# Causal attention multiplied by a SiLU feed-forward branch, plus residual

A Trainium2 kernel in raw Bass, and a series of changes to it. Each change is traced through the code, then its result is given.

The kernel runs eight batches of 512 tokens through layer normalisation, rotary causal attention and a gated feed-forward branch, whose SiLU output multiplies the attention projection before the residual is added. One Python function, `plan`, lists work items in a fixed order. The tensor, scalar, vector and gpsimd engines each walk that same list, with a prologue, a device loop over batch pairs and an epilogue. For each pair of heads, the `A` chunks fill `ps_a` and give row maxima, the `B` chunks fill `ps_b`, Exp writes `probs`, and gpsimd applies the causal mask; for every two pairs, `PV` accumulates four key tiles into `ps_o`. Only counted semaphores order the engines: `need` waits for a total that grows by a fixed amount per batch.

## The inputs

The reference program's inputs, by name, type and shape:

~~~text
L0_attn_x: float32 [8, 512, 256]
L0_attn_wq: float32 [256, 256]
L0_attn_bq: float32 [256]
L0_attn_wk: float32 [256, 256]
L0_attn_bk: float32 [256]
L0_attn_wv: float32 [256, 256]
L0_attn_bv: float32 [256]
L0_attn_wo: float32 [256, 256]
L0_attn_bo: float32 [256]
L0_ffn_w_gate: int32 [768, 256]
L0_ffn_w_up: int32 [768, 256]
L0_ffn_w_down: int32 [256, 768]
~~~

## The kernel

This version passes the check below.

~~~python
from contextlib import ExitStack
import numpy as np
import concourse.bass as bass
from concourse import mybir
ALU = mybir.AluOpType
ACT = mybir.ActivationFunctionType
AX = mybir.AxisListType
F32 = mybir.dt.float32
F32R = mybir.dt.float32r
I32 = mybir.dt.int32
BF16 = mybir.dt.bfloat16
P = 128
BATCH, SEQ, DM = 8, 512, 256
HEADS, HD = 16, 16
HID = 768
TT = SEQ // P
KT = DM // P
HT = HID // P
PAIRS = HEADS // 2
GROUPS = HEADS // 4
ST = 4 * HD
VW = HD + 1
CHUNKS = 6
SLOTS = 5
QSCALE = float(HD) ** -0.5
WSCALE = 1.0 / 127.0
EPS = 1e-5
NEG = -1e9 / QSCALE
C_ID, C_MASK, C_COS, C_SIN = 0, P, P + SEQ, P + SEQ + TT * HD
C_ALL = C_SIN + TT * HD
def shape_constants():
    inv_freq = (np.float32(1.0) / np.float32(10000.0) ** (np.arange(0, HD, 2, dtype=np.float32) / np.float32(HD)))
    freqs = np.arange(SEQ, dtype=np.float32)[:, None] * inv_freq.astype(np.float32)[None, :]
    cos, sin = np.cos(freqs), np.sin(freqs)
    cos2 = np.repeat(cos, 2, axis=1)
    sin2 = np.stack([-sin, sin], axis=-1).reshape(SEQ, HD)
    by_tile = lambda t: t.reshape(TT, P, HD).transpose(1, 0, 2).reshape(P, TT * HD)
    mask = np.zeros((P, SEQ), np.float32)
    mask[:, SEQ - P:] = np.where(np.arange(P)[None, :] > np.arange(P)[:, None], NEG, 0.0)
    return np.concatenate([np.eye(P, dtype=np.float32), mask, by_tile(cos2), by_tile(sin2)], axis=1).astype(np.float32)
B_PARTS = [[(h, kt, col) for kt, col in part] for part in ([(0, 0)], [(1, 0), (3, 384)], [(2, 0)]) for h in range(2)]
A_PARTS = [[(h, TT - 1 - kt, col) for h, kt, col in part] for part in B_PARTS]
WIDTH = [SEQ, SEQ, SEQ, SEQ, SEQ // 2, SEQ // 2]
def slot_of(c):
    return (c, 0) if c < 4 else (4, (c - 4) * (SEQ // 2))
P_AT = [[next((slot_of(c)[0], slot_of(c)[1] + col) for c, parts in enumerate(B_PARTS) for hh, k, col in parts
              if (hh, k) == (h, kt)) for h in range(2)] for kt in range(TT)]
PV_ORDER = [0, 1, 3, 2]
WORK = {"T2": ("act", "q_st2_ready"), "T1q": ("act", "q_st_ready"), "T1k": ("act", "k_st_ready"),
        "XT": ("act", "xt_ready"), "QK": ("dve", "qk_ready"), "V": ("dve", "v_ready"), "ON": ("dve", "attn_ready"),
        "AT": ("act", "at_ready"), "OP": ("dve", "prod_ready"), "FT": ("dve", "res_ready"), "G": ("act", "gated"),
        "U": ("dve", "hid_ready"), "DN": ("act", "silu_ready"), "WT": ("act", "wt_ready")}
WT_USES = 11
def plan(b):
    if b < 0:
        items = [("WQ", 0, 0), ("LN", 0, 0)] + [("XT", 0, k) for k in range(KT)]
        for tt in range(TT):
            items += [("QK", 0, tt), ("V", 0, tt), ("ROPE", 0, tt)]
        items += [("WT", 0, i) for i in range(WT_USES)] + [("FLAG", 0, 0)]
        items += [("HI", 0, n) for n in range(3)] + [("LO", 0, 0), ("LO", 0, 1)]
        items += [("T1q", 0, 0), ("T1k", 0, 0), ("G", 0, 0), ("U", 0, 0), ("T1q", 0, 1), ("T1k", 0, 1)]
        for c in range(CHUNKS):
            items += [("A", 0, c)] + ([("G", 0, c + 1), ("U", 0, c + 1), ("HL", 0, c)] if c + 1 < HT else [])
        items += [("MX", 0, 0), ("HL", 0, HT - 1), ("DN", 0, 0)]
        return items
    has_next, has_prev = b + 1 < BATCH, b > 0
    nb, pb = b + 1, b - 1
    ffn = lambda j: [("G", nb, j), ("U", nb, j)] + ([("HL", nb, j - 1)] if j else [])
    fill = {
        0: ([("LN", nb, 0)] if has_next else []) + [("DN", b, 1)],
        1: ([("XT", nb, 0), ("XT", nb, 1), ("QK", nb, 0), ("V", nb, 0), ("ROPE", nb, 0)] if has_next else [])
        + ([("ON", pb, 3)] if has_prev else [])
        + ([("QK", nb, 1), ("V", nb, 1), ("ROPE", nb, 1)] if has_next else []),
        2: ([("AT", pb, 0), ("AT", pb, 1)] if has_prev else [])
        + ([("QK", nb, 2), ("V", nb, 2), ("ROPE", nb, 2)] if has_next else []),
        3: ([("QK", nb, 3), ("V", nb, 3), ("ROPE", nb, 3)] if has_next else [])
        + ([("OP", pb, 0), ("OP", pb, 1)] if has_prev else []) + [("ON", b, 0)],
        4: ([("FT", pb, 0), ("FT", pb, 1)] if has_prev else []) + (ffn(0) if has_next else []),
        5: [("ON", b, 1)] + (ffn(1) + ffn(2) if has_next else []),
        6: (ffn(3) + ffn(4)) if has_next else [],
        7: [("ON", b, 2)] + (ffn(5) + [("HL", nb, 5), ("DN", nb, 0)] if has_next else []),
    }
    ahead = lambda kind, s: [(kind, b + s // PAIRS, s % PAIRS)] if s < PAIRS or has_next else []
    items = []
    for s in range(PAIRS):
        a = [[("A", b + (s + 1) // PAIRS, ((s + 1) % PAIRS) * CHUNKS + c)] if s + 1 < PAIRS or has_next else []
             for c in range(CHUNKS)]
        pv = [("PV", b if s else pb, (s // 2 - 1) % GROUPS)] if s % 2 == 0 and (s or has_prev) else []
        B = [[("B", b, s * CHUNKS + c)] for c in range(CHUNKS)]
        spine = [[("T2", b, s)] + ahead("LO", s + 2), a[0] + a[1], ahead("T1q", s + 2), a[2], pv, a[3],
                 ahead("T1k", s + 2), a[4], a[5] + ahead("MX", s + 1), B[0], B[1], B[2], B[3], B[4],
                 B[5] + ahead("HI", s + 3)]
        f, slots = fill[s], [1, 3, 5, 7, 8, 10, 11, 12, 13]
        at = 0
        for k, part in enumerate(spine):
            items += part
            if k in slots:
                upto = len(f) * (slots.index(k) + 1) // len(slots)
                items += f[at:upto]
                at = upto
    return items
def epilogue_plan():
    b = BATCH - 1
    return [("PV", b, 3), ("ON", b, 3), ("AT", b, 0), ("AT", b, 1), ("OP", b, 0), ("OP", b, 1), ("FT", b, 0), ("FT", b, 1)]
class Bank:
    def __init__(self):
        self.of, full, kinds, seen = {}, {"act": 0, "dve": 0}, {}, []
        for segment in [plan(b) for b in range(-1, BATCH)] + [epilogue_plan()]:
            for item in segment:
                if item[0] in WORK:
                    kind, first = item[0], WORK[item[0]][0]
                    full[first] += 1
                    kinds[kind] = kinds.get(kind, 0) + 1
                    self.of[item] = (len(seen) % 2, full[first], seen[-2] if len(seen) > 1 else None)
                    seen.append((kind, kinds[kind]))
        middle = [i[0] for i in plan(2) if i[0] in WORK]
        self.full_per = {e: sum(WORK[k][0] == e for k in middle) for e in full}
        self.kind_per = {k: middle.count(k) for k in WORK}
def build(nc, x, wq, bq, wk, bk, wv, bv, wo, bo, w_gate, w_up, w_down, consts, out):
    with ExitStack() as ctx:
        def sb(name, shape, dt):
            return ctx.enter_context(nc.sbuf_tensor(name, shape, dt))
        def sem(name):
            return ctx.enter_context(nc.semaphore(name))
        cst = sb("cst", [P, C_ALL], F32)
        ident = cst[:, C_ID:C_ID + P]
        bias3 = sb("bias3", [P, 3 * DM], F32)
        bo_col = sb("bo_col", [P, KT], F32)
        w3_hi = sb("w3_hi", [P, KT, 3 * DM], F32R)
        w3_lo = sb("w3_lo", [P, KT, 3 * DM], F32R)
        wo_hi = sb("wo_hi", [P, KT, DM], F32R)
        wo_lo = sb("wo_lo", [P, KT, DM], F32R)
        wgu_hi = sb("wgu_hi", [P, 2, KT, HID], F32R)
        wgu_lo = sb("wgu_lo", [P, 2, KT, HID], F32R)
        wd_hi = sb("wd_hi", [P, HT, DM], F32R)
        wd_lo = sb("wd_lo", [P, HT, DM], F32R)
        xn = sb("xn", [P, TT, DM], F32)
        stats = sb("stats", [P, TT, 6], F32)
        mean_var = sb("mean_var", [P, TT, 2], F32)
        rstd = sb("rstd", [P, TT], F32)
        minus_half = sb("minus_half", [P, TT], F32)
        xt_hi = sb("xt_hi", [P, KT, SEQ], F32R)
        xt_lo = sb("xt_lo", [P, KT, SEQ], F32R)
        qk_raw = sb("qk_raw", [P, 2, 2 * DM], F32)
        rope_b = sb("rope_b", [P, 2 * DM], F32)
        rot = sb("rot", [P, 2, TT, 2 * DM], F32)
        vals = sb("vals", [P, 2, TT, 288], F32)
        q_nat = sb("q_nat", [P, 4, TT, 2, ST], F32)
        k_nat = sb("k_nat", [P, 2, TT, 2, ST], F32)
        q_st = sb("q_st", [P, 2, SEQ], F32R)
        q_st2 = sb("q_st2", [P, 2, SEQ], F32R)
        k_st = sb("k_st", [P, 4, SEQ], F32R)
        row_max = sb("row_max", [P, 2, TT, 2], F32)
        masked = sb("masked", [P, 2, SEQ], BF16)
        probs = sb("probs", [P, 2 * SLOTS, SEQ], F32)
        o_t = sb("o_t", [P, SEQ], F32)
        inv_sum = sb("inv_sum", [P, TT, 4], F32)
        attn = sb("attn", [P, TT, DM], F32)
        at_hi = sb("at_hi", [P, KT, SEQ], F32R)
        at_lo = sb("at_lo", [P, KT, SEQ], F32R)
        hid = sb("hid", [P, 2, SEQ], F32)
        h_hi = sb("h_hi", [P, HT, SEQ], F32R)
        h_lo = sb("h_lo", [P, HT, SEQ], F32R)
        gate = sb("gate", [P, 2, KT, SEQ], F32)
        res = sb("res", [P, TT, DM], F32)
        lo_sq = sb("lo_sq", [P, 12], F32)
        flag_i = sb("flag_i", [P, 1], I32)
        w3_raw = rot[:, 0, :, :].rearrange("p t c -> p (t c)")[:, 0:KT * 3 * DM].rearrange("p (k c) -> p k c", k=KT)
        wo_raw = rot[:, 1, :, :].rearrange("p t c -> p (t c)")[:, 0:KT * DM].rearrange("p (k c) -> p k c", k=KT)
        w_nat = probs[:, 0:9, :].rearrange("p (w a) c -> p w (a c)", w=3)
        ps_a = [ctx.enter_context(nc.psum_tensor(f"ps_a{i}", [P, SEQ], F32)) for i in range(2)]
        ps_b = [ctx.enter_context(nc.psum_tensor(f"ps_b{i}", [P, SEQ], F32)) for i in range(3)]
        ps_o = ctx.enter_context(nc.psum_tensor("ps_o", [P, SEQ], F32))
        ps_w = [ctx.enter_context(nc.psum_tensor(f"ps_w{i}", [P, SEQ], F32)) for i in range(2)]
        const_in = sem("const_in"); w3_in = sem("w3_in"); ffn_w_in = sem("ffn_w_in"); x_in = sem("x_in")
        res_in = sem("res_in"); out_stored = sem("out_stored")
        full = {"act": sem("work_full_for_act"), "dve": sem("work_full_for_dve")}
        w3_hi_ready = sem("w3_hi_ready"); w3_ready = sem("w3_ready"); ffn_w_float = sem("ffn_w_float")
        wt_hi = sem("wt_hi"); wt_ready = sem("wt_ready"); lo_squares = sem("lo_squares"); lo_max = sem("lo_max"); flag_set = sem("flag_set")
        dve_passed = sem("dve_passed"); pool_passed = sem("pool_passed")
        zeroed = sem("zeroed"); half_set = sem("half_set")
        stats_ready = sem("stats_ready"); aggr_ready = sem("aggr_ready"); rstd_ready = sem("rstd_ready")
        xn_ready = sem("xn_ready")
        xt_hi_ready = sem("xt_hi_ready"); xt_ready = sem("xt_ready")
        qk_ready = sem("qk_ready"); v_ready = sem("v_ready"); rope_parts = sem("rope_parts"); rot_ready = sem("rot_ready")
        hi_ready = sem("hi_ready"); lo_ready = sem("lo_ready")
        q_st_ready = sem("q_st_ready"); k_st_ready = sem("k_st_ready"); q_st2_ready = sem("q_st2_ready")
        a_full = sem("a_full"); a_taken = sem("a_taken"); max_hi = sem("max_hi"); max_ready = sem("max_ready")
        b_full = sem("b_full"); exp_done = sem("exp_done"); masked_done = sem("masked_done")
        pv_done = sem("pv_done"); o_t_ready = sem("o_t_ready"); inv_ready = sem("inv_ready"); attn_ready = sem("attn_ready")
        at_hi_ready = sem("at_hi_ready"); at_ready = sem("at_ready"); prod_ready = sem("prod_ready"); res_ready = sem("res_ready")
        tanh_ready = sem("tanh_ready"); gated = sem("gated"); hid_ready = sem("hid_ready")
        h_hi_ready = sem("h_hi_ready"); h_ready = sem("h_ready"); silu_ready = sem("silu_ready")
        released = {"T2": q_st2_ready, "T1q": q_st_ready, "T1k": k_st_ready, "XT": xt_ready, "QK": qk_ready, "V": v_ready,
                    "ON": attn_ready, "AT": at_ready, "OP": prod_ready, "FT": res_ready, "G": gated, "U": hid_ready,
                    "DN": silu_ready, "WT": wt_ready}
        bank = Bank()
        MIDDLE = (BATCH - 2) // 2
        def need(eng, s, value, per_batch, it, apart=None):
            if it is not None:
                assert value > 0
                wait = eng.wait_ge(s, it * (2 * per_batch) + value)
                if apart:
                    wait.then_inc(apart, 1)
            elif value > 0:
                eng.wait_ge(s, value)
        def run(eng, do):
            for item in plan(-1) + plan(0):
                do(item, None)
            with eng.Fori(0, MIDDLE) as it:
                for item in plan(1) + plan(2):
                    do(item, it)
            for item in plan(BATCH - 1) + epilogue_plan():
                do(item, None)
        def wait_full(eng, name, item, it):
            need(eng, full[name], bank.of[item][1], bank.full_per[name], it)
        def w_of(item):
            return ps_w[bank.of[item][0]]
        def wt_cols(i):
            return P * (2 if i < 8 and i % 2 else 4)
        def wt_view(gate_up, down, i):
            if i < 8:
                w, k, half = i // 4, i // 2 % 2, i % 2
                return gate_up[:, w, k, half * 512:half * 512 + wt_cols(i)]
            return down[:, 2 * (i - 8):2 * (i - 8) + 2, :].rearrange("p j d -> p (j d)")
        def tanh_at(b, j):
            return b * (HT + KT) + j + 1
        def rot_of(b, pair, which):
            c = which * DM + pair * 2 * HD
            return rot[:, b % 2, :, c:c + 2 * HD].rearrange("p t (h c) -> p t h c", h=2)
        CONST_LOADS = 1 + 3 + KT
        block = ctx.enter_context(nc.Block())
        @block.sync
        def _(sp):
            by_tile = lambda ap: ap.rearrange("(t p) d -> p t d", p=P)
            sp.dma_start(xn[:], by_tile(x[0])).then_inc(x_in, 16)
            for j, w in enumerate((wq, wk, wv)):
                sp.dma_start(w3_raw[:, :, j * DM:(j + 1) * DM], by_tile(w)).then_inc(w3_in, 16)
            sp.dma_start(wo_raw, by_tile(wo)).then_inc(w3_in, 16)
            sp.dma_start(cst[:], consts).then_inc(const_in, 16)
            for j, v in enumerate((bq, bk, bv)):
                sp.dma_start(bias3[:, j * DM:(j + 1) * DM],
                             v.rearrange("(a d) -> a d", a=1).broadcast_to([P, DM])).then_inc(const_in, 16)
            for k in range(KT):
                sp.dma_start(bo_col[:, k:k + 1], bo[k * P:(k + 1) * P].rearrange("(p a) -> p a", a=1)).then_inc(const_in, 16)
            for j, w in enumerate((w_gate, w_up)):
                sp.dma_start(w_nat[:, j, :].bitcast(I32).rearrange("p (t d) -> p t d", d=DM), by_tile(w)).then_inc(ffn_w_in, 16)
            sp.dma_start(w_nat[:, 2, :].bitcast(I32).rearrange("p (t d) -> p t d", d=HID), by_tile(w_down)).then_inc(ffn_w_in, 16)
            sp.dma_start(res[:], by_tile(x[0])).then_inc(res_in, 16)
            sp.wait_ge(xt_ready, KT)
            sp.dma_start(xn[:], by_tile(x[1])).then_inc(x_in, 16)
            with sp.Fori(1, BATCH - 1) as b:
                sp.wait_ge(xt_ready, b * KT + KT)
                sp.dma_start(xn[:], x[bass.ds(b + 1, 1), :, :].rearrange("a (t p) d -> p (a t) d", p=P)).then_inc(x_in, 16)
                sp.wait_ge(res_ready, b * 2)
                sp.dma_start(out[bass.ds(b - 1, 1), :, :].rearrange("a (t p) d -> p (a t) d", p=P), res[:]).then_inc(out_stored, 16)
                sp.wait_ge(out_stored, b * 16)
                sp.dma_start(res[:], x[bass.ds(b, 1), :, :].rearrange("a (t p) d -> p (a t) d", p=P)).then_inc(res_in, 16)
            for b in (BATCH - 2, BATCH - 1):
                sp.wait_ge(res_ready, (b + 1) * 2)
                sp.dma_start(by_tile(out[b]), res[:]).then_inc(out_stored, 16)
                sp.wait_ge(out_stored, (b + 1) * 16)
                if b + 1 < BATCH:
                    sp.dma_start(res[:], by_tile(x[b + 1])).then_inc(res_in, 16)
        @block.tensor
        def _(pe):
            flag = {}
            def take_bank(item, it):
                before = bank.of[item][2]
                if before:
                    need(pe, released[before[0]], before[1], bank.kind_per[before[0]], it)
                return w_of(item)
            def done(ins, item):
                ins.then_inc(full[WORK[item[0]][0]], 1)
            def group(dst, terms, middle=()):
                for i, (w, m) in enumerate(terms):
                    if middle and i == 1:
                        with pe.If(flag["has_lo"] > 0):
                            for wl, ml in middle:
                                pe.matmul(dst, wl, ml, start=False, stop=False)
                    last = pe.matmul(dst, w, m, start=(i == 0), stop=(i == len(terms) - 1))
                return last
            def do(item, it):
                kind, b, i = item
                n = b * PAIRS + i
                if kind == "WQ":
                    pe.wait_ge(const_in, 16 * CONST_LOADS)
                elif kind == "XT":
                    need(pe, xn_ready, (b + 1) * TT, TT, it)
                    dst = take_bank(item, it)
                    for tt in range(TT):
                        last = pe.transpose(dst[:, tt * P:(tt + 1) * P], xn[:, tt, i * P:(i + 1) * P], ident)
                    done(last, item)
                elif kind in ("QK", "V"):
                    if kind == "QK" and i == 0:
                        need(pe, xt_ready, (b + 1) * KT, KT, it)
                        if b == 0:
                            pe.wait_ge(w3_ready, 2)
                    dst = take_bank(item, it)
                    c0, c1 = (0, 2 * DM) if kind == "QK" else (2 * DM, 3 * DM)
                    tok = slice(i * P, (i + 1) * P)
                    terms = []
                    for k in range(KT):
                        terms += [(xt_hi[:, k, tok], w3_hi[:, k, c0:c1]), (xt_hi[:, k, tok], w3_lo[:, k, c0:c1]),
                                  (xt_lo[:, k, tok], w3_hi[:, k, c0:c1])]
                    done(group(dst[:, 0:c1 - c0], terms), item)
                elif kind == "WT":
                    if i == 0:
                        pe.wait_ge(ffn_w_float, 3)
                    dst = take_bank(item, it)
                    if i < 8:
                        w, k, half = i // 4, i // 2 % 2, i % 2
                        for a, t in enumerate(range(4 * half, min(4 * half + 4, HT))):
                            last = pe.transpose(dst[:, a * P:(a + 1) * P], w_nat[:, w, t * DM + k * P:t * DM + (k + 1) * P], ident)
                    else:
                        for a, (j, m) in enumerate([(2 * (i - 8) + jj, m) for jj in range(2) for m in range(KT)]):
                            last = pe.transpose(dst[:, a * P:(a + 1) * P], w_nat[:, 2, m * HID + j * P:m * HID + (j + 1) * P], ident)
                    done(last, item)
                elif kind == "FLAG":
                    pe.wait_ge(flag_set, 1)
                    flag["has_lo"] = pe.value_load(flag_i[0:1, 0:1], min_val=0, max_val=1)
                elif kind in ("T1q", "T1k"):
                    if kind == "T1q":
                        need(pe, lo_ready, 2 * (n + 1), 2 * PAIRS, it)
                    dst = take_bank(item, it)
                    for tt in range(TT):
                        src = (q_nat[:, i % 4, tt] if kind == "T1q" else k_nat[:, i % 2, tt]).rearrange("p h c -> p (h c)")
                        last = pe.transpose(dst[:, tt * P:(tt + 1) * P], src, ident)
                    done(last, item)
                elif kind == "T2":
                    need(pe, max_ready, n + 1, PAIRS, it)
                    dst = take_bank(item, it)
                    for tt in range(TT):
                        last = pe.transpose(dst[:, tt * P:(tt + 1) * P], q_nat[:, i % 4, tt].rearrange("p h c -> p (h c)"), ident)
                    done(last, item)
                elif kind == "A":
                    pair, c = divmod(i, CHUNKS)
                    m = b * PAIRS * CHUNKS + i
                    if c == 0:
                        need(pe, q_st_ready, b * PAIRS + pair + 1, PAIRS, it)
                        need(pe, k_st_ready, b * PAIRS + pair + 1, PAIRS, it)
                    need(pe, a_taken, m - 1, PAIRS * CHUNKS, it)
                    for h, qt, col in A_PARTS[c]:
                        rows = slice(h * ST, h * ST + 3 * HD)
                        w = (qt + 1) * P
                        last = pe.matmul(ps_a[i % 2][:, col:col + w], q_st[rows, pair % 2, qt * P:(qt + 1) * P],
                                         k_st[rows, pair % 4, 0:w], start=True, stop=True)
                    last.then_inc(a_full, 1)
                elif kind == "B":
                    pair, c = divmod(i, CHUNKS)
                    if c == 0:
                        need(pe, q_st2_ready, b * PAIRS + pair + 1, PAIRS, it)
                    per = PAIRS * CHUNKS
                    need(pe, exp_done, b * per + i - 2, per, it)
                    for h, kt, col in B_PARTS[c]:
                        rows = slice(h * ST, (h + 1) * ST)
                        w = SEQ - kt * P
                        last = pe.matmul(ps_b[i % 3][:, col:col + w], k_st[rows, pair % 4, kt * P:(kt + 1) * P],
                                         q_st2[rows, pair % 2, kt * P:SEQ], start=True, stop=True)
                    last.then_inc(b_full, 1)
                elif kind == "PV":
                    g = b * GROUPS + i
                    need(pe, o_t_ready, g, GROUPS, it)
                    need(pe, v_ready, (b + 1) * TT, TT, it)
                    for step, kt in enumerate(PV_ORDER):
                        if step != 2:
                            need(pe, masked_done, CHUNKS * (2 * g + 1) + (2, 4, 0, 6)[step], PAIRS * CHUNKS, it)
                        for hh in range(4):
                            slot, col = P_AT[kt][hh % 2]
                            head = 4 * i + hh
                            last = pe.matmul(ps_o[32 * hh:32 * hh + 32, kt * P:SEQ],
                                             vals[:, b % 2, kt, head * VW:head * VW + 32],
                                             probs[:, (hh // 2) * SLOTS + slot, col:col + SEQ - kt * P],
                                             start=(step == 0), stop=(step == TT - 1), skip_group_check=True)
                    last.then_inc(pv_done, 1)
                elif kind == "ON":
                    need(pe, o_t_ready, b * GROUPS + i + 1, GROUPS, it)
                    dst = take_bank(item, it)
                    for tt in range(TT):
                        last = pe.transpose(dst[:, tt * P:(tt + 1) * P], o_t[:, tt * P:(tt + 1) * P], ident)
                    done(last, item)
                elif kind == "AT":
                    need(pe, attn_ready, (b + 1) * GROUPS, GROUPS, it)
                    dst = take_bank(item, it)
                    for tt in range(TT):
                        last = pe.transpose(dst[:, tt * P:(tt + 1) * P], attn[:, tt, i * P:(i + 1) * P], ident)
                    done(last, item)
                elif kind == "OP":
                    need(pe, at_ready, (b + 1) * KT, KT, it)
                    dst = take_bank(item, it)
                    col = slice(i * P, (i + 1) * P)
                    terms = []
                    for k in range(KT):
                        terms += [(wo_hi[:, k, col], at_hi[:, k, :]), (wo_lo[:, k, col], at_hi[:, k, :]),
                                  (wo_hi[:, k, col], at_lo[:, k, :])]
                    done(group(dst[:, :], terms), item)
                elif kind == "FT":
                    need(pe, prod_ready, (b + 1) * KT, KT, it)
                    dst = take_bank(item, it)
                    for a, (tt, m) in enumerate([(2 * i + t, m) for t in range(2) for m in range(KT)]):
                        last = pe.transpose(dst[:, a * P:(a + 1) * P], hid[:, m, tt * P:(tt + 1) * P], ident)
                    done(last, item)
                elif kind in ("G", "U"):
                    if kind == "G" and i == 0:
                        need(pe, xt_ready, (b + 1) * KT, KT, it)
                    dst = take_bank(item, it)
                    w, col = (0 if kind == "G" else 1), slice(i * P, (i + 1) * P)
                    terms = [(wgu_hi[:, w, k, col], xt[:, k, :]) for k in range(KT) for xt in (xt_hi, xt_lo)]
                    low = [(wgu_lo[:, w, k, col], xt_hi[:, k, :]) for k in range(KT)]
                    done(group(dst[:, :], terms, low), item)
                elif kind == "DN":
                    need(pe, h_ready, (b + 1) * HT, HT, it)
                    dst = take_bank(item, it)
                    col = slice(i * P, (i + 1) * P)
                    terms = [(wd_hi[:, j, col], h[:, j, :]) for j in range(HT) for h in (h_hi, h_lo)]
                    low = [(wd_lo[:, j, col], h_hi[:, j, :]) for j in range(HT)]
                    done(group(dst[:, :], terms, low), item)
            run(pe, do)
        @block.scalar
        def _(act):
            def do(item, it):
                kind, b, i = item
                n = b * PAIRS + i
                if kind == "WQ":
                    act.wait_ge(w3_in, 64)
                    nc.scalar.copy(w3_hi[:], w3_raw).then_inc(w3_hi_ready, 1)
                    nc.scalar.copy(wo_hi[:], wo_raw).then_inc(w3_hi_ready, 1)
                elif kind == "XT":
                    wait_full(act, "act", item, it)
                    nc.scalar.copy(xt_hi[:, i, :], w_of(item)[:, :]).then_inc(xt_hi_ready, 1)
                elif kind == "WT":
                    wait_full(act, "act", item, it)
                    nc.scalar.copy(wt_view(wgu_hi, wd_hi, i), w_of(item)[:, 0:wt_cols(i)]).then_inc(wt_hi, 1)
                elif kind in ("T1q", "T1k", "T2"):
                    wait_full(act, "act", item, it)
                    dst, ready = {"T1q": (q_st[:, i % 2, :], q_st_ready), "T1k": (k_st[:, i % 4, :], k_st_ready),
                                  "T2": (q_st2[:, i % 2, :], q_st2_ready)}[kind]
                    nc.scalar.copy(dst, w_of(item)[:, :]).then_inc(ready, 1)
                elif kind == "B":
                    pair, c = divmod(i, CHUNKS)
                    m = b * PAIRS * CHUNKS + i
                    need(act, b_full, m + 1, PAIRS * CHUNKS, it)
                    if c == 0:
                        need(act, pv_done, (b * PAIRS + pair) // 2, GROUPS, it)
                    slot, col = slot_of(c)
                    nc.scalar.activation(probs[:, (pair % 2) * SLOTS + slot, col:col + WIDTH[c]], ps_b[i % 3][:, 0:WIDTH[c]], ACT.Exp,
                                         scale=QSCALE).then_inc(exp_done, 1)
                elif kind == "PV":
                    need(act, pv_done, b * GROUPS + i + 1, GROUPS, it)
                    nc.scalar.copy(o_t[:, :], ps_o[:, :]).then_inc(o_t_ready, 1)
                elif kind == "AT":
                    wait_full(act, "act", item, it)
                    nc.scalar.copy(at_hi[:, i, :], w_of(item)[:, :]).then_inc(at_hi_ready, 1)
                elif kind == "G":
                    wait_full(act, "act", item, it)
                    if i >= 2:
                        need(act, h_ready, b * HT + i - 1, HT, it)
                    elif b:
                        need(act, silu_ready, b * KT, KT, it)
                    nc.scalar.activation(hid[:, i % 2, :], w_of(item)[:, :], ACT.Tanh,
                                         scale=0.5 * WSCALE).then_inc(tanh_ready, 1)
                elif kind == "HL":
                    need(act, hid_ready, b * HT + i + 1, HT, it)
                    nc.scalar.copy(h_hi[:, i, :], hid[:, i % 2, :]).then_inc(h_hi_ready, 1)
                elif kind == "DN":
                    wait_full(act, "act", item, it)
                    nc.scalar.activation(hid[:, i, :], w_of(item)[:, :], ACT.Tanh,
                                         scale=0.5 * WSCALE).then_inc(tanh_ready, 1)
            run(act, do)
        @block.vector
        def _(dve):
            def do(item, it):
                kind, b, i = item
                n = b * PAIRS + i
                if kind == "WQ":
                    nc.vector.memset(q_nat[:], 0.0).then_inc(zeroed, 1)
                    nc.vector.memset(k_nat[:], 1.0).then_inc(zeroed, 1)
                    nc.vector.memset(vals[:], 1.0).then_inc(zeroed, 1)
                    nc.vector.memset(lo_sq[:], 0.0).then_inc(zeroed, 1)
                    dve.wait_ge(w3_hi_ready, 2)
                    nc.vector.tensor_tensor(w3_lo[:], w3_raw, w3_hi[:].bitcast(F32), ALU.subtract).then_inc(w3_ready, 1)
                    nc.vector.tensor_tensor(wo_lo[:], wo_raw, wo_hi[:].bitcast(F32), ALU.subtract).then_inc(w3_ready, 1)
                    dve.wait_ge(ffn_w_in, 48)
                    for w in range(3):
                        nc.vector.tensor_copy(w_nat[:, w, :], w_nat[:, w, :].bitcast(I32)).then_inc(ffn_w_float, 1)
                    dve.wait_ge(const_in, 16 * CONST_LOADS)
                    dve.wait_ge(zeroed, 4)
                elif kind == "LN":
                    need(dve, x_in, 16 * (b + 1), 16, it)
                    need(dve, aggr_ready, TT * b, TT, it)
                    for tt in range(TT):
                        nc.vector.bn_stats(stats[:, tt, :], xn[:, tt, :]).then_inc(stats_ready, 1)
                    need(dve, stats_ready, TT * (b + 1), TT, it, apart=dve_passed)
                    for tt in range(TT):
                        nc.vector.bn_aggr(mean_var[:, tt, :], stats[:, tt, :]).then_inc(aggr_ready, 1)
                elif kind == "XT":
                    need(dve, xt_hi_ready, b * KT + i + 1, KT, it)
                    nc.vector.tensor_tensor(xt_lo[:, i, :], w_of(item)[:, :], xt_hi[:, i, :].bitcast(F32), ALU.subtract)\
                        .then_inc(xt_ready, 1)
                elif kind == "QK":
                    wait_full(dve, "dve", item, it)
                    need(dve, rot_ready, b * TT + i - 1, TT, it)
                    nc.vector.tensor_tensor(qk_raw[:, i % 2, :], w_of(item)[:, :], bias3[:, 0:2 * DM], ALU.add)\
                        .then_inc(qk_ready, 1)
                elif kind == "V":
                    wait_full(dve, "dve", item, it)
                    v3 = vals[:, b % 2, i, 0:HEADS * VW].rearrange("p (h c) -> p h c", c=VW)[:, :, 0:HD]
                    nc.vector.tensor_tensor(v3, w_of(item)[:, 0:DM].rearrange("p (h c) -> p h c", c=HD),
                                            bias3[:, 2 * DM:3 * DM].rearrange("p (h c) -> p h c", c=HD), ALU.add)\
                        .then_inc(v_ready, 1)
                elif kind == "WT":
                    dve.wait_ge(wt_hi, i + 1)
                    hi, lo = wt_view(wgu_hi, wd_hi, i), wt_view(wgu_lo, wd_lo, i)
                    nc.vector.tensor_tensor(lo, w_of(item)[:, 0:wt_cols(i)], hi.bitcast(F32), ALU.subtract)\
                        .then_inc(wt_ready, 1)
                elif kind == "FLAG":
                    dve.wait_ge(wt_ready, WT_USES)
                    for w in range(WT_USES):
                        lo = wt_view(wgu_lo, wd_lo, w).bitcast(F32)
                        if w:
                            dve.wait_ge(lo_squares, w)
                        nc.vector.tensor_tensor_reduce(out=masked[:, 0, 0:wt_cols(w)], in0=lo, in1=lo, scale=1.0, scalar=0.0,
                                                       op0=ALU.mult, op1=ALU.max, accum_out=lo_sq[:, w:w + 1])\
                            .then_inc(lo_squares, 1)
                    dve.wait_ge(lo_squares, WT_USES)
                    nc.vector.tensor_reduce(lo_sq[:, 11:12], lo_sq[:, 0:WT_USES], AX.X, ALU.max).then_inc(lo_squares, 1)
                    dve.wait_ge(lo_max, 1)
                    nc.vector.tensor_scalar(flag_i[:], lo_sq[:, 0:1], 0.0, None, ALU.is_gt).then_inc(flag_set, 1)
                elif kind == "LO":
                    need(dve, hi_ready, 4 * (n + 1), 4 * PAIRS, it)
                    qn, kn = q_nat[:, i % 4, :, :, :], k_nat[:, i % 2, :, :, :]
                    nc.vector.tensor_tensor(qn[:, :, :, 2 * HD:3 * HD], rot_of(b, i, 0), qn[:, :, :, 0:HD], ALU.subtract)\
                        .then_inc(lo_ready, 1)
                    nc.vector.tensor_tensor(kn[:, :, :, HD:2 * HD], rot_of(b, i, 1), kn[:, :, :, 0:HD], ALU.subtract)\
                        .then_inc(lo_ready, 1)
                elif kind == "A":
                    pair, c = divmod(i, CHUNKS)
                    m = b * PAIRS * CHUNKS + i
                    if c == 0:
                        need(dve, max_ready, b * PAIRS + pair - 1, PAIRS, it)
                    need(dve, a_taken, m - 1, PAIRS * CHUNKS, it)
                    need(dve, a_full, m + 1, PAIRS * CHUNKS, it, apart=dve_passed)
                    for h, qt, col in A_PARTS[c]:
                        w = (qt + 1) * P
                        last = nc.vector.tensor_tensor_reduce(
                            out=masked[:, i % 2, col:col + w], in0=ps_a[i % 2][:, col:col + w], in1=cst[:, C_MASK + SEQ - w:C_MASK + SEQ],
                            scale=1.0, scalar=-3e38, op0=ALU.add, op1=ALU.max, accum_out=row_max[:, pair % 2, qt, h:h + 1])
                    last.then_inc(a_taken, 1)
                elif kind == "MX":
                    need(dve, a_taken, (n + 1) * CHUNKS, PAIRS * CHUNKS, it)
                    mx, qn = row_max[:, i % 2, :, :], q_nat[:, i % 4, :, :, :]
                    nc.vector.tensor_scalar(qn[:, :, :, 3 * HD].bitcast(F32R), mx, -1.0, None, ALU.mult).then_inc(max_hi, 1)
                    need(dve, max_hi, n + 1, PAIRS, it)
                    nc.vector.scalar_tensor_tensor(out=qn[:, :, :, 3 * HD + 1], in0=mx, scalar=-1.0, in1=qn[:, :, :, 3 * HD],
                                                   op0=ALU.mult, op1=ALU.subtract).then_inc(max_ready, 1)
                elif kind == "ON":
                    wait_full(dve, "dve", item, it)
                    o4 = w_of(item)[:, :].rearrange("p (t h c) -> p t h c", t=TT, h=4)
                    g = b * GROUPS + i
                    need(dve, attn_ready, g, GROUPS, it)
                    nc.vector.reciprocal(inv_sum[:], o4[:, :, :, HD]).then_inc(inv_ready, 1)
                    need(dve, inv_ready, g + 1, GROUPS, it)
                    nc.vector.tensor_tensor(attn[:, :, i * 64:(i + 1) * 64].rearrange("p t (h c) -> p t h c", h=4),
                                            o4[:, :, :, 0:HD], inv_sum[:].rearrange("p t (h a) -> p t h a", a=1)
                                            .broadcast_to([P, TT, 4, HD]), ALU.mult).then_inc(attn_ready, 1)
                elif kind == "AT":
                    need(dve, at_hi_ready, b * KT + i + 1, KT, it)
                    nc.vector.tensor_tensor(at_lo[:, i, :], w_of(item)[:, :], at_hi[:, i, :].bitcast(F32), ALU.subtract)\
                        .then_inc(at_ready, 1)
                elif kind == "OP":
                    wait_full(dve, "dve", item, it)
                    nc.vector.scalar_tensor_tensor(out=hid[:, i, :], in0=w_of(item)[:, :], scalar=bo_col[:, i:i + 1],
                                                   in1=gate[:, b % 2, i, :], op0=ALU.add, op1=ALU.mult).then_inc(prod_ready, 1)
                elif kind == "FT":
                    wait_full(dve, "dve", item, it)
                    if i == 0:
                        need(dve, res_in, 16 * (b + 1), 16, it)
                    r = res[:, 2 * i:2 * i + 2, :].rearrange("p t d -> p (t d)")
                    nc.vector.scalar_tensor_tensor(out=r, in0=w_of(item)[:, :], scalar=0.5 * WSCALE, in1=r,
                                                   op0=ALU.mult, op1=ALU.add).then_inc(res_ready, 1)
                elif kind == "G":
                    need(dve, tanh_ready, tanh_at(b, i), HT + KT, it)
                    nc.vector.scalar_tensor_tensor(out=hid[:, i % 2, :], in0=hid[:, i % 2, :], scalar=1.0,
                                                   in1=w_of(item)[:, :], op0=ALU.add, op1=ALU.mult).then_inc(gated, 1)
                elif kind == "U":
                    wait_full(dve, "dve", item, it)
                    need(dve, gated, b * HT + i + 1, HT, it)
                    nc.vector.scalar_tensor_tensor(out=hid[:, i % 2, :], in0=w_of(item)[:, :], scalar=0.5 * WSCALE * WSCALE,
                                                   in1=hid[:, i % 2, :], op0=ALU.mult, op1=ALU.mult).then_inc(hid_ready, 1)
                elif kind == "HL":
                    need(dve, h_hi_ready, b * HT + i + 1, HT, it)
                    nc.vector.tensor_tensor(h_lo[:, i, :], hid[:, i % 2, :], h_hi[:, i, :].bitcast(F32), ALU.subtract)\
                        .then_inc(h_ready, 1)
                elif kind == "DN":
                    need(dve, tanh_ready, tanh_at(b, HT + i), HT + KT, it)
                    nc.vector.scalar_tensor_tensor(out=gate[:, b % 2, i, :], in0=hid[:, i, :], scalar=1.0,
                                                   in1=w_of(item)[:, :], op0=ALU.add, op1=ALU.mult).then_inc(silu_ready, 1)
            run(dve, do)
        @block.gpsimd
        def _(pool):
            def do(item, it):
                kind, b, i = item
                n = b * PAIRS + i
                if kind == "WQ":
                    pool.wait_ge(const_in, 16 * CONST_LOADS)
                    nc.gpsimd.memset(minus_half[:], -0.5).then_inc(half_set, 1)
                    pool.wait_ge(half_set, 1)
                    pool.wait_ge(zeroed, 4)
                elif kind == "LN":
                    need(pool, xn_ready, TT * b, TT, it)
                    need(pool, aggr_ready, TT * (b + 1), TT, it, apart=pool_passed)
                    nc.gpsimd.tensor_scalar(rstd[:], mean_var[:, :, 1], EPS, None, ALU.add).then_inc(rstd_ready, 1)
                    need(pool, rstd_ready, 2 * b + 1, 2, it)
                    nc.gpsimd.tensor_tensor(rstd[:], rstd[:], minus_half[:], ALU.pow).then_inc(rstd_ready, 1)
                    need(pool, rstd_ready, 2 * b + 2, 2, it, apart=pool_passed)
                    for tt in range(TT):
                        nc.gpsimd.tensor_scalar(xn[:, tt, :], xn[:, tt, :], mean_var[:, tt, 0:1], rstd[:, tt:tt + 1],
                                                ALU.subtract, ALU.mult).then_inc(xn_ready, 1)
                elif kind == "ROPE":
                    need(pool, qk_ready, b * TT + i + 1, TT, it)
                    need(pool, rot_ready, b * TT + i, TT, it)
                    src = qk_raw[:, i % 2, :]
                    dst = rot[:, b % 2, i, :]
                    by_head = lambda ap: ap.rearrange("p (h c) -> p h c", c=HD)
                    by_two = lambda ap: ap.rearrange("p (h j e) -> p h j e", j=HD // 2, e=2)
                    cos = cst[:, C_COS + i * HD:C_COS + (i + 1) * HD].rearrange("p (a c) -> p a c", a=1).broadcast_to([P, 2 * HEADS, HD])
                    sin = cst[:, C_SIN + i * HD:C_SIN + (i + 1) * HD].rearrange("p (a j e) -> p a j e", a=1, e=2)\
                        .broadcast_to([P, 2 * HEADS, HD // 2, 2])
                    nc.gpsimd.tensor_tensor(by_head(dst), by_head(src), cos, ALU.mult).then_inc(rope_parts, 1)
                    for e in range(2):
                        nc.gpsimd.tensor_tensor(by_two(rope_b[:])[:, :, :, e], by_two(src)[:, :, :, 1 - e], sin[:, :, :, e],
                                                ALU.mult).then_inc(rope_parts, 1)
                    need(pool, rope_parts, 3 * (b * TT + i + 1), 3 * TT, it)
                    nc.gpsimd.tensor_tensor(dst, dst, rope_b[:], ALU.add).then_inc(rot_ready, 1)
                elif kind == "HI":
                    need(pool, rot_ready, (b + 1) * TT, TT, it)
                    need(pool, q_st2_ready, n - 3, PAIRS, it)
                    need(pool, k_st_ready, n - 1, PAIRS, it, apart=pool_passed)
                    qn, kn = q_nat[:, i % 4], k_nat[:, i % 2]
                    for nat, which, places in ((qn, 0, (0, 1)), (kn, 1, (0, 2))):
                        for at in places:
                            nc.gpsimd.tensor_copy(nat[:, :, :, at * HD:(at + 1) * HD].bitcast(F32R), rot_of(b, i, which))\
                                .then_inc(hi_ready, 1)
                elif kind == "B":
                    pair, c = divmod(i, CHUNKS)
                    m = b * PAIRS * CHUNKS + i
                    need(pool, exp_done, m + 1, PAIRS * CHUNKS, it, apart=pool_passed)
                    blocks = [col for _, _, col in B_PARTS[c]]
                    slot, col = slot_of(c)
                    pr = probs[:, (pair % 2) * SLOTS + slot, col:col + WIDTH[c]]
                    if len(blocks) == 1:
                        v, pattern = pr[:, 0:P], [[1, P]]
                    else:
                        a = pr[:, 0:P]
                        ap = list(a.ap)
                        v = bass.AP(tensor=a.tensor, offset=a.offset, ap=[list(ap[0]), [blocks[1], 2], [1, P]])
                        pattern = [[0, 2], [1, P]]
                    nc.gpsimd.affine_select(out=v, in_=v, compare_op=ALU.is_ge, fill=0.0, base=0, pattern=pattern,
                                            channel_multiplier=-1).then_inc(masked_done, 1)
                elif kind == "FLAG":
                    pool.wait_ge(lo_squares, WT_USES + 1)
                    nc.gpsimd.partition_all_reduce(lo_sq[:, 0:1], lo_sq[:, 11:12], P, bass.bass_isa.ReduceOp.max).then_inc(lo_max, 1)
            run(pool, do)
_INS = ["L0_attn_x", "L0_attn_wq", "L0_attn_bq", "L0_attn_wk", "L0_attn_bk", "L0_attn_wv", "L0_attn_bv", "L0_attn_wo",
        "L0_attn_bo", "L0_ffn_w_gate", "L0_ffn_w_up", "L0_ffn_w_down"]
def kernel(**inputs):
    import concourse.bacc as bacc
    from concourse.bass_utils import run_bass_kernel_spmd
    nc = bacc.Bacc("TRN2", target_bir_lowering=False, num_devices=1)
    arrays = {name: np.ascontiguousarray(inputs[name]) for name in _INS}
    arrays["shape_constants"] = shape_constants()
    args = [nc.dram_tensor(name, a.shape, mybir.dt.from_np(a.dtype), kind="ExternalInput").ap()
            for name, a in arrays.items()]
    result = nc.dram_tensor("result", (BATCH, SEQ, DM), F32, kind="ExternalOutput").ap()
    build(nc, *args, result)
    r = run_bass_kernel_spmd(nc, [arrays], core_ids=[0])
    return r.results[0]["result"]
~~~

## The check

Each version is built for the chip and then run in the instruction-level simulator with its race detector on. The run must end, and the outputs must be finite and agree with the reference within bounds. A version can fail by a data race (a PSUM bank conflict among them), a semaphore race, a deadlock, NaN or inf, wrong values, a read of memory that it has not written, or a refusal by the build. The simulator fills memory that was never written with NaN and refuses most reads of bytes that still belong to an earlier tile.

## Change 1, to the kernel above

~~~diff
--- before.py
+++ after.py
@@ -20,8 +20,7 @@
 GROUPS = HEADS // 4
 ST = 4 * HD
 VW = HD + 1
-CHUNKS = 6
-SLOTS = 5
+CHUNKS = 5
 QSCALE = float(HD) ** -0.5
 WSCALE = 1.0 / 127.0
 EPS = 1e-5
@@ -86,11 +85,10 @@
         a = [[("A", b + (s + 1) // PAIRS, ((s + 1) % PAIRS) * CHUNKS + c)] if s + 1 < PAIRS or has_next else []
              for c in range(CHUNKS)]
         pv = [("PV", b if s else pb, (s // 2 - 1) % GROUPS)] if s % 2 == 0 and (s or has_prev) else []
-        B = [[("B", b, s * CHUNKS + c)] for c in range(CHUNKS)]
-        spine = [[("T2", b, s)] + ahead("LO", s + 2), a[0] + a[1], ahead("T1q", s + 2), a[2], pv, a[3],
-                 ahead("T1k", s + 2), a[4], a[5] + ahead("MX", s + 1), B[0], B[1], B[2], B[3], B[4],
-                 B[5] + ahead("HI", s + 3)]
-        f, slots = fill[s], [1, 3, 5, 7, 8, 10, 11, 12, 13]
+        spine = [[("T2", b, s)] + ahead("LO", s + 2), a[0], a[1], ahead("T1q", s + 2), a[2], pv, a[3],
+                 ahead("T1k", s + 2), a[4] + ahead("MX", s + 1), [("B", b, s * CHUNKS)], [("B", b, s * CHUNKS + 1)],
+                 [("B", b, s * CHUNKS + 2)], [("B", b, s * CHUNKS + 3)], [("B", b, s * CHUNKS + 4)] + ahead("HI", s + 3)]
+        f, slots = fill[s], [2, 4, 5, 7, 8, 10, 11, 12]
         at = 0
         for k, part in enumerate(spine):
             items += part
@@ -152,7 +150,7 @@
         k_st = sb("k_st", [P, 4, SEQ], F32R)
         row_max = sb("row_max", [P, 2, TT, 2], F32)
         masked = sb("masked", [P, 2, SEQ], BF16)
-        probs = sb("probs", [P, 2 * SLOTS, SEQ], F32)
+        probs = sb("probs", [P, 2 * CHUNKS, SEQ], F32)
         o_t = sb("o_t", [P, SEQ], F32)
         inv_sum = sb("inv_sum", [P, TT, 4], F32)
         attn = sb("attn", [P, TT, DM], F32)
@@ -351,7 +349,8 @@
                     if c == 0:
                         need(pe, q_st2_ready, b * PAIRS + pair + 1, PAIRS, it)
                     per = PAIRS * CHUNKS
-                    need(pe, exp_done, b * per + i - 2, per, it)
+                    if i >= 3 or b > 0:
+                        need(pe, exp_done, b * per + (i - 2 if i >= 3 else (0, -2, -1)[i]), per, it)
                     for h, kt, col in B_PARTS[c]:
                         rows = slice(h * ST, (h + 1) * ST)
                         w = SEQ - kt * P
@@ -364,13 +363,13 @@
                     need(pe, v_ready, (b + 1) * TT, TT, it)
                     for step, kt in enumerate(PV_ORDER):
                         if step != 2:
-                            need(pe, masked_done, CHUNKS * (2 * g + 1) + (2, 4, 0, 6)[step], PAIRS * CHUNKS, it)
+                            need(pe, masked_done, CHUNKS * (2 * g + 1) + (2, 4, 0, 5)[step], PAIRS * CHUNKS, it)
                         for hh in range(4):
-                            slot, col = P_AT[kt][hh % 2]
+                            c, col = P_AT[kt][hh % 2]
                             head = 4 * i + hh
                             last = pe.matmul(ps_o[32 * hh:32 * hh + 32, kt * P:SEQ],
                                              vals[:, b % 2, kt, head * VW:head * VW + 32],
-                                             probs[:, (hh // 2) * SLOTS + slot, col:col + SEQ - kt * P],
+                                             probs[:, (hh // 2) * CHUNKS + c, col:col + SEQ - kt * P],
                                              start=(step == 0), stop=(step == TT - 1), skip_group_check=True)
                     last.then_inc(pv_done, 1)
                 elif kind == "ON":
@@ -442,8 +441,7 @@
                     need(act, b_full, m + 1, PAIRS * CHUNKS, it)
                     if c == 0:
                         need(act, pv_done, (b * PAIRS + pair) // 2, GROUPS, it)
-                    slot, col = slot_of(c)
-                    nc.scalar.activation(probs[:, (pair % 2) * SLOTS + slot, col:col + WIDTH[c]], ps_b[i % 3][:, 0:WIDTH[c]], ACT.Exp,
+                    nc.scalar.activation(probs[:, (pair % 2) * CHUNKS + c, :], ps_b[i % 3][:, :], ACT.Exp,
                                          scale=QSCALE).then_inc(exp_done, 1)
                 elif kind == "PV":
                     need(act, pv_done, b * GROUPS + i + 1, GROUPS, it)
@@ -646,8 +644,7 @@
                     m = b * PAIRS * CHUNKS + i
                     need(pool, exp_done, m + 1, PAIRS * CHUNKS, it, apart=pool_passed)
                     blocks = [col for _, _, col in B_PARTS[c]]
-                    slot, col = slot_of(c)
-                    pr = probs[:, (pair % 2) * SLOTS + slot, col:col + WIDTH[c]]
+                    pr = probs[:, (pair % 2) * CHUNKS + c, :]
                     if len(blocks) == 1:
                         v, pattern = pr[:, 0:P], [[1, P]]
                     else:
~~~

The change sets `CHUNKS` to five and adapts the plan, `probs` indexing, waits and Exp width, while `B_PARTS`, `A_PARTS` and `P_AT` stay as printed. Two things are to be checked: whether the five chunks visited produce every `row_max` entry and every `probs` block that `P_AT` names, and whether the full-width Exp reads only `ps_b` columns that the same chunk's matmuls have written.

`A_PARTS` still has six entries, and the last two are `[(0, 1, 0)]` and `[(1, 1, 0)]`. With `CHUNKS` at five, `divmod(i, CHUNKS)` and the plan visit `c` 0 to 4 only. The sole writer of the maxima is `accum_out=row_max[:, pair % 2, qt, h:h + 1]`, so the entry for `qt` 1, `h` 1 is never written, and no memset covers `row_max`. `MX` waits for `(n + 1) * CHUNKS` increments of `a_taken`, five for pair 0, and gets them. Its `tensor_scalar` then reads all of `row_max[:, i % 2, :, :]`, including the unwritten column. The first such read is `("MX", 0, 0)` in `plan(-1)`.

`B_PARTS[4]` is `[(0, 2, 0)]`, 256 columns wide, while Exp now reads `ps_b[i % 3][:, :]`. Columns 256–511 still hold scores from three chunks earlier, which is chunk 1: head 1, key tile 0. `P_AT` sends head 1's key tile 2 to slot 4, column 256, so `PV` would use those foreign weights. This second fault comes later, because every pair's `MX` precedes its `B` items.

Verdict: it reads memory that it has not written, or goes out of bounds.

Result: the version read memory that it had not written, or went out of bounds.

~~~text
RuntimeError: Attempt to read data for sbuf tensor row_max (id: 33) accessed memory that's partially uninitialized
~~~

## Change 2, to the kernel above

~~~diff
--- before.py
+++ after.py
@@ -351,7 +351,8 @@
                     if c == 0:
                         need(pe, q_st2_ready, b * PAIRS + pair + 1, PAIRS, it)
                     per = PAIRS * CHUNKS
-                    need(pe, exp_done, b * per + i - 2, per, it)
+                    if i >= 3 or b > 0:
+                        need(pe, exp_done, b * per + (i - 2 if i >= 3 else (0, -2, -1)[i]), per, it)
                     for h, kt, col in B_PARTS[c]:
                         rows = slice(h * ST, (h + 1) * ST)
                         w = SEQ - kt * P
~~~

The change replaces the tensor engine's single `exp_done` wait before each score chunk with one that treats the first three chunks of a batch separately. Two things are to be checked: whether the Exp that last read `ps_b[i % 3]` has finished before chunks 1 and 2 of a new batch overwrite it, and whether chunk 0's wait for `b * per` can always be met without deadlock.

`CHUNKS` is six, so `per` is 48, a multiple of three, and `ps_b[i % 3]` rotates evenly across batches. For batch b, banks 0, 1 and 2 were last read by the previous batch's chunks 45, 46 and 47, which bring `exp_done` to 48b − 2, 48b − 1 and 48b. The tuple `(0, -2, -1)` asks for 48b, 48b − 2 and 48b − 1, so the entries for chunks 1 and 2 are each one short. Chunk 0, however, precedes both in the tensor engine's list, and its wait has already required 48b; the count never falls, so all three banks are free. From `i` 3 on, the value is still `b * per + i - 2`. In batch 0 the skipped values were −2, −1 and 0, for which `need` emits nothing.

At `s` 0 with b > 0, the spine places `PV` for the previous batch's group 3 ahead of `B[0]`. Its last step waits for `masked_done` at 6 × (8b − 1) + 6 = 48b. The gpsimd select giving the 48b-th increment itself waited for `exp_done` 48b. Chunk 0's wait is therefore already met when reached and closes no circle.

Verdict: it passes the check.

Result: the version passed the check.

## Change 3, to the kernel above

~~~diff
--- before.py
+++ after.py
@@ -359,19 +359,20 @@
                                          q_st2[rows, pair % 2, kt * P:SEQ], start=True, stop=True)
                     last.then_inc(b_full, 1)
                 elif kind == "PV":
-                    g = b * GROUPS + i
-                    need(pe, o_t_ready, g, GROUPS, it)
-                    need(pe, v_ready, (b + 1) * TT, TT, it)
-                    for step, kt in enumerate(PV_ORDER):
-                        if step != 2:
-                            need(pe, masked_done, CHUNKS * (2 * g + 1) + (2, 4, 0, 6)[step], PAIRS * CHUNKS, it)
-                        for hh in range(4):
-                            slot, col = P_AT[kt][hh % 2]
-                            head = 4 * i + hh
-                            last = pe.matmul(ps_o[32 * hh:32 * hh + 32, kt * P:SEQ],
-                                             vals[:, b % 2, kt, head * VW:head * VW + 32],
-                                             probs[:, (hh // 2) * SLOTS + slot, col:col + SEQ - kt * P],
-                                             start=(step == 0), stop=(step == TT - 1), skip_group_check=True)
+                    group_, step = divmod(i, TT)
+                    g, kt = b * GROUPS + group_, PV_ORDER[step]
+                    if step == 0:
+                        need(pe, o_t_ready, g, GROUPS, it)
+                        need(pe, v_ready, (b + 1) * TT, TT, it)
+                    if step != 2:
+                        need(pe, masked_done, CHUNKS * (2 * g + 1) + (2, 4, 0, 6)[step], PAIRS * CHUNKS, it)
+                    for hh in range(4):
+                        slot, col = P_AT[kt][hh % 2]
+                        head = 4 * group_ + hh
+                        last = pe.matmul(ps_o[32 * hh:32 * hh + 32, kt * P:SEQ],
+                                         vals[:, b % 2, kt, head * VW:head * VW + 32],
+                                         probs[:, (hh // 2) * SLOTS + slot, col:col + SEQ - kt * P],
+                                         start=(step == 0), stop=(step == TT - 1), skip_group_check=True)
                     last.then_inc(pv_done, 1)
                 elif kind == "ON":
                     need(pe, o_t_ready, b * GROUPS + i + 1, GROUPS, it)
~~~

The change rewrites the tensor engine's `PV` branch so that one item performs one key-tile step, with group and step decoded from `i`. Two things are to be checked: whether `plan` and `epilogue_plan` issue `PV` items numbered as group times `TT` plus step, and whether the `pv_done` counts awaited by the scalar engine mean that all four steps into `ps_o` are complete.

`plan` still emits `("PV", ..., (s // 2 - 1) % GROUPS)` and `epilogue_plan` emits `("PV", b, 3)`, so `i` is only 0 to 3. `divmod(i, TT)` makes `group_` 0 and `step` equal to `i`. Item `i` 2 is therefore step 2, `kt` 3, which waits for no `masked_done`.

In batch 7 that item comes at `s` 6. For `hh` 2 it reads `probs` slot 1 × 5 + 2 = 7, column 384. Pair 5's chunk 2 wrote that block, and its `affine_select` gives increment 336 + 33 = 369 of `masked_done`. The largest count the tensor engine has awaited is 6 × 57 + 4 = 346, in item 1. In batch 7 the other path from gpsimd, `hi_ready` through `lo_ready`, ends at `("HI", 7, 7)`, issued at `s` 4 before pair 5's selects, because `ahead("HI", s + 3)` is empty afterwards. Nothing orders this read of `probs` after the mask.

The scalar engine copies `ps_o` at each `pv_done`, so it takes one more step each time and groups 1 to 3 are never computed. Those wrong values would be compared only after the run; the unordered read occurs within it.

Verdict: it fails with a data race.

Result: the version failed with a data race.

~~~text
RaceCondition: Single-core race (core 0)
READ(probs) without proper synchronization with prior op WRITE(probs) which is Pool instruction #810, but this READ is only synchronized with Pool instructions through #807.
Prior Instruction I-7516 :  PL TensorScalarAffineSelect wait:S[exp_done]>=369 out=[dt.float32@probs_set+3584:[[5120, 128], [384, 2], [1, 128]]] in=[R[Pool_zero], dt.float32@probs_set+3584:[[5120, 128], [384, 2], [1, 128]]] base=0 pattern=[[0, 2], [1, 128]] channel_multiplier=-1 compare_op=AluOpType.is_ge fill_value=nan  update:S[masked_done]++1
Current Instruction I-3302 :  PE Matmult out=[dt.float32@ps_o_set+33152:[[512, 32], [1, 128]]] in=[dt.float32@probs_set+3968:[[5120, 128], [1, 128]], dt.float32@vals_set+2050:[[2304, 128], [1, 32]]] start_tensor_calc=False stop_tensor_calc=False tile_size=(128, 32) tile_position=(0, 64) 
~~~

## Change 4, to the kernel above

~~~diff
--- before.py
+++ after.py
@@ -86,11 +86,10 @@
         a = [[("A", b + (s + 1) // PAIRS, ((s + 1) % PAIRS) * CHUNKS + c)] if s + 1 < PAIRS or has_next else []
              for c in range(CHUNKS)]
         pv = [("PV", b if s else pb, (s // 2 - 1) % GROUPS)] if s % 2 == 0 and (s or has_prev) else []
-        B = [[("B", b, s * CHUNKS + c)] for c in range(CHUNKS)]
-        spine = [[("T2", b, s)] + ahead("LO", s + 2), a[0] + a[1], ahead("T1q", s + 2), a[2], pv, a[3],
-                 ahead("T1k", s + 2), a[4], a[5] + ahead("MX", s + 1), B[0], B[1], B[2], B[3], B[4],
-                 B[5] + ahead("HI", s + 3)]
-        f, slots = fill[s], [1, 3, 5, 7, 8, 10, 11, 12, 13]
+        spine = [[("T2", b, s)] + ahead("LO", s + 2), a[0], a[1], ahead("T1q", s + 2), a[2], pv, a[3],
+                 ahead("T1k", s + 2), a[4] + ahead("MX", s + 1), [("B", b, s * CHUNKS)], [("B", b, s * CHUNKS + 1)],
+                 [("B", b, s * CHUNKS + 2)], [("B", b, s * CHUNKS + 3)], [("B", b, s * CHUNKS + 4)] + ahead("HI", s + 3)]
+        f, slots = fill[s], [2, 4, 5, 7, 8, 10, 11, 12]
         at = 0
         for k, part in enumerate(spine):
             items += part
@@ -152,7 +151,7 @@
         k_st = sb("k_st", [P, 4, SEQ], F32R)
         row_max = sb("row_max", [P, 2, TT, 2], F32)
         masked = sb("masked", [P, 2, SEQ], BF16)
-        probs = sb("probs", [P, 2 * SLOTS, SEQ], F32)
+        probs = sb("probs", [P, 2 * CHUNKS, SEQ], F32)
         o_t = sb("o_t", [P, SEQ], F32)
         inv_sum = sb("inv_sum", [P, TT, 4], F32)
         attn = sb("attn", [P, TT, DM], F32)
~~~

The change makes the spine in `plan` issue five `A` and five `B` chunks per pair and sizes `probs` by `2 * CHUNKS`, with `CHUNKS` still six. Two things are to be checked: whether the enlarged `probs` fits in SBUF beside the other tensors, and whether the chunks issued bring `a_taken` and the other per-chunk semaphores to the counts that waits such as `MX`'s require.

`probs` becomes `[P, 2 * CHUNKS, SEQ]` in `F32`: 12 × 512 × 4 = 24,576 bytes per partition in place of 20,480. Adding the declared sizes from `cst` through `gate`, without padding, gives 210,216 bytes. The largest are `wgu_hi`, `wgu_lo`, `h_hi` and `h_lo` at 12,288 each, `rot` at 16,384 and `probs`. `res` needs another 4,096, making 214,312. The Trainium skill's SBUF page gives 224 KiB per partition less 16 KiB of descriptor scratch, so about 208 KiB, or about 212,800 bytes, is usable. The allocation of `res` does not fit, and `build` stops there, before it emits any instruction.

The spine also issues only `a[0]` to `a[4]`. `plan(-1)` issues all six `A` chunks of pair 0, bringing `a_taken` to 6; `plan(0)` adds five for pair 1, making 11. `("MX", 0, 1)` waits on the vector engine for 2 × 6 = 12. Only that engine's own later `A` items raise `a_taken`, and they stand behind this wait, so it could never pass. That second fault needs a built kernel; the allocation is met first.

Verdict: the build refuses it.

Result: the version was refused by the build.

~~~text
AssertionError: ran out of SBUF while allocating tensor res (dt.float32[128, 4, 256]); need 4096B, have 2560B (base=226784, top=229344)
  line 674, in kernel: build(nc, *args, result)
  line 164, in build: res = sb("res", [P, TT, DM], F32)
  line 121, in sb: return ctx.enter_context(nc.sbuf_tensor(name, shape, dt))
~~~
